# A change to a kernel

A Trainium2 kernel in raw Bass. Each change is traced through the code before it is run; then its result is given, and at the end why.

## The inputs

From the reference program:

~~~python
kernel_name = 'mk_gnn_resnorm_d2_gnn_r8_b1e5bc'
~~~

The reference program's inputs, by name, type and shape:

~~~text
x: float32 [6250, 128]
src: int32 [106250]
dst: int32 [106250]
edge_attr_64: float32 [106250, 64]
edge_weight: float32 [106250]
L0_gnn_w1: float32 [128, 128]
L0_gnn_w2: float32 [128, 128]
L0_gnn_a: float32 [1, 128]
L1_gnn_We1: float32 [64, 128]
L1_gnn_be1: float32 [128]
L1_gnn_We2: float32 [128, 128]
L1_gnn_be2: float32 [128]
L1_gnn_Wt: float32 [1, 128]
L1_gnn_bt: float32 [128]
L1_gnn_Wn1: float32 [256, 128]
L1_gnn_bn1: float32 [128]
L1_gnn_Wn2: float32 [128, 128]
L1_gnn_bn2: float32 [128]
~~~

## The kernel

This version passes the check below. Parts that the changes do not touch are left out, as marked.

~~~python
from contextlib import ExitStack
import concourse.bass as bass
from concourse import mybir
ALU = mybir.AluOpType
ACT = mybir.ActivationFunctionType
F32 = mybir.dt.float32
BF16 = mybir.dt.bfloat16
I32 = mybir.dt.int32
AX = mybir.AxisListType
P = 128
C = 128
NODES = 6250
EDGES = 106250
HEADS = 8
HC = C // HEADS
DC = HEADS + 1
EC = 64
NB = -(-NODES // P)
NCH = 7
# ... lines 20 to 26 stand in the diff
RG = 4
LASTQ = NQ - (NG - 1) * GQ
W = 64
NP = 6400
HALO = 2
BT = GT + 2 * HALO
NO_NODE = 30000
BIG = float(2 ** 100)
EPS = 1e-5
NT = -(-EDGES // P)
UB = 4
NU = NB // UB
# ... lines 39 to 45 stand in the diff
    if is_int(value) and value <= 0:
        return
    eng.wait_ge(sem, value)
def build(nc, x, src, dst, attr, ew, w1, w2, a, We1, be1, We2, be2, Wt, bt, Wn1, bn1, Wn2, bn2,
          hi_d, y_d, rel_d, scan_d, max_d, sum_d, agg_d, out):
    with ExitStack() as ctx:
        def sb(name, shape, dt=F32):
            return ctx.enter_context(nc.sbuf_tensor(name, shape, dt))
        def sem(name):
            return ctx.enter_context(nc.semaphore(name))
        T = sb("T", [P, 2 * NB, 3, C], BF16)
        acc = sb("acc", [P, 2, NP])
        L = sb("L", [P, RG, BT * HEADS])
        G = sb("G", [P, RG, GT * C])
        Dbc = sb("Dbc", [P, RG, GT * P], BF16)
        ohT = sb("ohT", [P, GQ, QE], BF16)
        oh = sb("oh", [P, GT * W])
        msg = sb("msg", [P, GT * C])
        V = sb("V", [P, GQ, QE])
        E = sb("E", [P, GQ, QE])
# ... lines 66 to 75 left out
        R64 = sb("R64", [P, NQ * 4])
        IDX = sb("IDX", [P, NQ * 4], I32)
        idx = sb("idx", [P, RG, GT], I32)
        baseR = sb("baseR", [1, NQ], I32)
        tabR = sb("tabR", [1, NQ], I32)
        ident = sb("ident", [P, P])
# ... lines 82 to 84 left out
        iotaF = sb("iotaF", [P, W])
# ... lines 86 to 88 left out
        cols = sb("cols", [P, 8])
        W12 = sb("W12", [P, 2 * C])
        wE1 = sb("wE1", [EC, C])
        wE2 = sb("wE2", [P, C])
        wN1 = sb("wN1", [P, 2, C])
        wN2 = sb("wN2", [P, C])
        bn1B = sb("bn1B", [P, C])
        bn2B = sb("bn2B", [P, C])
# ... lines 97 to 99 left out
        sd = sb("sd", [P, 2, NCH])
        rs = sb("rs", [P, 2, NCH])
        nm = sb("nm", [P, 2, NCH])
        rd = sb("rd", [P, NCH, HEADS])
        TF = T[:, :, :, :].rearrange("p b k c -> p (b k c)").bitcast(F32)
        xN = TF[:, 0:NB * C].rearrange("p (b c) -> p b c", b=NB)
# ... lines 106 to 128 stand in the diff
        DSTx = halves[:, 8 * NQ:12 * NQ].bitcast(I32)
        LG = acc[:, :, :].rearrange("p k n -> p (k n)")
        hiT, xR, oldR = G[:, 0, 0:C], G[:, 0, C:2 * C], G[:, 0, 2 * C:3 * C + DC]
        newR, R = G[:, 1, 0:C + DC], G[:, 1, 2 * C:3 * C + DC]
        Dc, same, apart = V[:, 0, 0:P], V[:, 0, P:2 * P], V[:, 0, 2 * P:3 * P]
        xRT, u3, uM, atT = V[:, 1, 0:P], V[:, 1, P:2 * P], V[:, 1, 2 * P:3 * P], V[0:EC, 1, 3 * P:4 * P]
# ... lines 135 to 142 left out
        CW = NCH * C
# ... lines 144 to 155 left out
        twS = G[:, 0, 0:QE]
        efS = G[:, 0, QE:2 * QE]
        zS = G[:, 1, 0:QE]
        hS = G[:, 1, QE:2 * QE]
        ohB = G[:, 2, 0:4 * W]
        accH = acc[:, 0, :]
        accD = acc[0:DC, 1, :]
        ps = [ctx.enter_context(nc.psum_tensor(f"ps{i}", [P, 512], F32)) for i in range(8)]
        s_w = sem("weights_loaded")
# ... lines 165 to 171 stand in the diff
        s_c = sem("constants_made")
        s_c2 = sem("constants_step")
        s_p = sem("prologue_vector_steps")
        s_xt = sem("x_transposed")
        s_xtc = sem("x_transposed_copied")
        s_hp = sem("hi_ready")
        s_hh = sem("hj_ready")
        s_hic = sem("hi_copied")
        s_h1 = sem("hj_first_parts")
        s_hr = sem("hj_remainders")
# ... lines 182 to 188 stand in the diff
        s_zero = sem("accumulators_cleared")
        s_idx = sem("indices_staged")
        s_g = [[sem(f"rows_gathered_{i}_{j}") for j in range(GQ)] for i in range(RG)]
# ... lines 192 to 229 left out
        s_flag = sem("edges_judged")
        s_odd_q = sem("oddities_found")
        s_odd_s = sem("oddities_summed")
# ... lines 233 to 277 left out
        def run_edges(eng, edge):
            for q in range(2 * RB):
                edge(q, q % RB, q // RB)
            with eng.Fori(2, NQ // RB - 1) as k:
                for r in range(RB):
                    edge(k * RB + r, r, k)
            for q in range(NQ - RB, NQ + 4):
# ... lines 285 to 339 stand in the diff
                first = max(b0 - 1, 0)
                sp.dma_start(T[W:P, 2 * first + 1:2 * b1 - 1:2, :, :],
# ... lines 342 to 348 stand in the diff
                             ).then_inc(s_pre["tables"], 16)
                sp.dma_start(sum_d.rearrange("(p b) c -> p (b c)", p=P), LG[:, 0:NB * (C + DC)]
                             ).then_inc(s_pre["tables"], 16)
                sp.wait_ge(s_2["turn"], NT + 1)
                with sp.Fori(0, NB) as b:
                    sp.wait_ge(s_2["back"], b + 1)
                    passed(sp, "sp")
                    sp.dma_start(oldR, sum_d[bass.ds(b * P, P), :]).then_inc(s_2["loaded"], 16)
                sp.wait_ge(s_2["back"], NB + 1)
# ... lines 358 to 372 left out
            def load_x(c):
# ... lines 374 to 376 left out
                b1 = min((c + 1) * NCH, FB)
                if b1 < (c + 1) * NCH:
                    sp.dma_start(xc[c % 2][0:NODES - FB * P, NCH - 1, :], x[FB * P:NODES, :]).then_inc(s_mx[c % 2], 16)
                sp.dma_start(xc[c % 2][:, 0:b1 - c * NCH, :],
                             x[c * CW:b1 * P, :].rearrange("(b p) c -> p b c", p=P)).then_inc(s_mx[c % 2], 16)
            load_x(0)
            load_x(1)
            for c in range(NC):
                load_x(c + 2)
# ... lines 386 to 392 stand in the diff
                def load_tile(t, n):
                    sp.wait_ge(s_3["turn"], t + 1)
                    passed(sp, "sp")
                    sp.dma_start(at0[0:n, :], attr[bass.ds(t * P, n), :]).then_inc(s_3["at"], 16)
                    sp.dma_start(ew0[:, 0:n], ew[bass.ds(t * P, n)].rearrange("(o e) -> o e", o=1)
                                 .to_broadcast([P, n])).then_inc(s_3["ew"], 16)
# ... lines 399 to 432 left out
            for c in range(NC):
                sp.wait_ge(s_f["x1"], c + 1)
                b1 = min((c + 1) * NCH, FB)
                sp.dma_start(out[c * CW:b1 * P, :].rearrange("(b p) c -> p b c", p=P),
                             yS[c % 2][:, 0:b1 - c * NCH, :]).then_inc(s_out[c % 2], 16)
            last = yS[(NC - 1) % 2]
# ... lines 439 to 442 left out
        def _(pool):
# ... lines 444 to 457 left out
                               pattern=[[1, P]], channel_multiplier=-HEADS).then_inc(s_c2, 1)
            pool.wait_ge(s_c2, 9)
            pool.affine_select(out=X16[:, :], in_=X16[:, :], compare_op=ALU.is_ge, fill=0.0, base=HEADS - 1,
# ... lines 461 to 471 stand in the diff
                                            ).then_inc(done, 16)
                def scattered(row, table, done):
                    pool.indirect_dma_start(out=table, out_offset=bass.IndirectOffsetOnAxis(ap=idx[:, 0, 1:2], axis=0),
                                            in_=row, in_offset=None).then_inc(done, 16)
                pool.wait_ge(s_pre["tables"], 32)
                pool.wait_ge(s_pre["rows"], 1)
# ... lines 478 to 501 left out
            with pool.Else():
                def step(g, s, n):
# ... lines 504 to 509 left out
                    for t in range(quads(f) * 4):
                        pool.indirect_dma_start(
                            out=G[:, s, t * C:(t + 1) * C], out_offset=None, in_=hi_d[:, :],
                            in_offset=bass.IndirectOffsetOnAxis(ap=idx[:, s, t:t + 1], axis=0)).then_inc(s_g[s][t // 4], 16)
# ... lines 514 to 520 stand in the diff
                                            ).then_inc(s_3["rows"], 16)
                pool.wait_ge(s_3["table"], 16)
                pool.sem_inc(s_3["turn"], 1)
                with pool.Fori(0, NT) as t:
# ... lines 525 to 534 left out
            with pool.Else():
                def gather_y(q, r):
# ... lines 537 to 539 left out
                    for t in range(4):
                        pool.indirect_dma_start(
                            out=Yb[:, r, t * C:(t + 1) * C], out_offset=None, in_=y_d[:, :],
                            in_offset=bass.IndirectOffsetOnAxis(ap=idx[:, r, t:t + 1], axis=0)).then_inc(s_gy[r], 16)
                for q in range(RB):
                    gather_y(q, q)
# ... lines 546 to 577 stand in the diff
                act.wait_ge(s_hr, unit + 1)
                act.activation(unit_of(unit, 1, blocks), hjr[:, r, 0:blocks, :], ACT.Copy).then_inc(s_h2, 1)
            def first_part(unit, r, blocks=UB):
                act.wait_ge(s_hh, unit + 1)
                act.activation(unit_of(unit, 0, blocks), HJ[r][:, 0:blocks * C].rearrange("p (b c) -> p b c", b=blocks),
                               ACT.Copy).then_inc(s_h1, 1)
            for r in range(4):
# ... lines 585 to 590 stand in the diff
                    second_part(4 * k + r - 1, (r - 1) % 4)
            first_part(NU, 0, 1)
# ... lines 593 to 599 stand in the diff
                    ins.then_inc(done, 1)
                with act.Fori(0, NT) as t:
                    act.wait_ge(s_1["turn"], t + 1)
                    stage_rows(t, (IDX, DSTi, DSTx), s_1["idx"])
                    act.wait_ge(s_1["xt"], t + 1)
                    act.activation(xRT, ps[0][:, 0:P], ACT.Copy).then_inc(s_1["xc"], 1)
                    act.wait_ge(s_1["u"], t + 1)
                    act.activation(u3, ps[2][:, 0:P], ACT.Copy, scale=0.3).then_inc(s_1["v"], 1)
                    act.wait_ge(s_1["log"], t + 1)
                    act.activation(LG[:, bass.ds(t * HEADS, HEADS)], ps[3][:, 0:HEADS], ACT.Copy).then_inc(s_1["lc"], 1)
# ... lines 610 to 667 left out
            for c in range(NC + 1):
                if c >= 1:
                    act.wait_ge(s_m["xT"], c)
                    need(act, s_m["y"], c - 1)
                    act.activation(x1T[:, 0:512], ps[2][:, :], ACT.Copy).then_inc(s_m["xTc"], 1)
                    act.activation(x1T[:, 512:CW], ps[3][:, 0:CW - 512], ACT.Copy).then_inc(s_m["xTc"], 1)
# ... lines 674 to 680 stand in the diff
                    act.activation(idx[:, 0, 1:2], DSTi[:, bass.ds(t, 1)], ACT.Copy).then_inc(s_3["idx"], 1)
                    act.wait_ge(s_3["h1"], t + 1)
                    act.activation(r1T, ps[2][:, 0:P], ACT.Relu, bias=cols[:, 1:2]).then_inc(s_3["r1"], 1)
                    act.wait_ge(s_3["ew"], 16 * (t + 1))
                    act.activation(twT, ew0, ACT.Sigmoid, bias=cols[:, 4:5], scale=cols[:, 3:4]).then_inc(s_3["tw"], 1)
                    act.wait_ge(s_3["zs"], t + 1)
                    act.activation(hR, zR, ACT.Relu).then_inc(s_3["h"], 1)
            with act.Else():
                def stage_b(q, r):
                    act.activation(idx[:, r, 0:4], IDX[:, bass.ds(q * 4, 4)], ACT.Copy).then_inc(s_b["idx"], 1)
                for q in range(RB):
                    stage_b(q, q)
                def edge(q, r, k):
# ... lines 694 to 706 left out
                    if h is not None:
                        act.wait_ge(s_b["h1"], h + 1)
                        need(act, s_b["ef"], h)
                        act.activation(r1S, ps[1][:, :], ACT.Relu, bias=cols[:, 1:2]).then_inc(s_b["r1"], 1)
# ... lines 711 to 716 left out
        def _(dve):
            steps = [0]
            def settled(ins):
# ... lines 720 to 770 stand in the diff
            settled(dve.tensor_scalar(tabR[:, :], baseR[:, :], -W, None, ALU.bitwise_and))
            dve.tensor_scalar(tabR[:, :], tabR[:, :], 3.0 * C / W, None, ALU.mult).then_inc(s_tab, 1)
            def remainder(unit, r, blocks=UB):
                dve.wait_ge(s_h1, unit + 1)
                hj = HJ[r][:, 0:blocks * C].rearrange("p (b c) -> p b c", b=blocks)
                dve.tensor_tensor(hjr[:, r, 0:blocks, :], hj, unit_of(unit, 0, blocks),
                                  ALU.subtract).then_inc(s_hr, 1)
            def third_part(unit, r, blocks=UB):
                dve.wait_ge(s_h2, unit + 1)
                dve.tensor_tensor(unit_of(unit, 2, blocks), hjr[:, r, 0:blocks, :], unit_of(unit, 1, blocks),
                                  ALU.subtract).then_inc(s_h3, 1)
# ... lines 782 to 789 left out
            remainder(NU, 0, 1)
            third_part(NU - 1, 3)
            third_part(NU, 0, 1)
            dve.wait_ge(s_sw, 16 * 6)
            dve.wait_ge(s_h3, NU + 1)
# ... lines 795 to 801 stand in the diff
                dve.memset(msg[:, 0:NB * HEADS], -1e30).then_inc(s_pre["fill"], 1)
                dve.memset(R[:, C:C + 1], 1.0)
                dve.wait_ge(s_pre["dst"], 1)
                settled(dve.tensor_tensor(DSTf.rearrange("p (q j) -> p q j", j=4),
                                          ps[0][:, 0:NQ].unsqueeze(2).to_broadcast([P, NQ, 4]),
                                          R64[:, :].rearrange("p (q j) -> p q j", j=4), ALU.add))
                settled(dve.tensor_scalar(DSTf, DSTf, float(NODES), None, ALU.min))
                dve.tensor_scalar(DSTx, DSTf, float(NODES - 1), None, ALU.min)
                dve.tensor_copy(DSTi, DSTf).then_inc(s_pre["rows"], 1)
# ... lines 811 to 815 left out
                with dve.Fori(0, NT) as t:
# ... lines 817 to 826 left out
                    for k in range(2):
                        ins = dve.tensor_tensor(LM[:, 4 * k:4 * k + 4, :],
# ... lines 829 to 855 left out
            with dve.Else():
# ... lines 857 to 864 left out
                def step(g, s, n):
# ... lines 866 to 874 left out
                    def add(j):
# ... lines 876 to 880 left out
                        w_ = acc[:, 0, bass.ds(base, W)]
                        dve.tensor_tensor(w_, AG[j % 2][:, 0:W], w_, ALU.add).then_inc(s_acc, 1)
                        w_ = accD[:, bass.ds(base, W)]
# ... lines 884 to 954 left out
            for c in range(NC + 2):
                if c < NC:
# ... lines 957 to 966 left out
                    for k, (b0, n) in enumerate(BANKS):
                        ins = dve.tensor_tensor(
# ... lines 969 to 977 left out
                if c >= 2:
                    dve.wait_ge(s_m["y"], c - 1)
                    need(dve, s_yw[c % 2], 16 * ((c - 2) // 2))
                    for k, (b0, n) in enumerate(BANKS):
                        ins = dve.tensor_tensor(yS[c % 2][:, b0:b0 + n, :],
# ... lines 983 to 987 left out
            def add_shares(b):
                dve.tensor_scalar(share, bn2B[:, :], count[:, bass.ds(b, 1)], None,
                                  ALU.mult).then_inc(s_share, 1)
                dve.wait_ge(s_share, b + 1)
                row = X1[:, bass.ds(b, 1), :].rearrange("p b c -> p (b c)")
                dve.scalar_tensor_tensor(out=row, in0=row, scalar=2.0, in1=share, op0=ALU.mult,
# ... lines 994 to 1000 stand in the diff
                    dve.wait_ge(s_3["t"], t + 1)
                    dve.tensor_copy(atT, ps[0][0:EC, 0:P]).then_inc(s_3["tc"], 1)
                    dve.wait_ge(s_3["ef"], t + 1)
                    dve.wait_ge(s_3["tw"], t + 1)
                    dve.scalar_tensor_tensor(out=efT, in0=ps[3][:, 0:P], scalar=cols[:, 2:3], in1=twT,
                                             op0=ALU.add, op1=ALU.mult).then_inc(s_3["efs"], 1)
                    dve.wait_ge(s_3["z"], t + 1)
                    dve.wait_ge(s_3["rows"], 32 * (t + 1))
                    dve.tensor_tensor(zR, ps[4][:, 0:C], hiT, ALU.add).then_inc(s_3["zs"], 1)
                    dve.wait_ge(s_3["sum"], t + 1)
                    dve.tensor_tensor(newR[:, 0:C], ps[5][:, 0:C], oldR[:, 0:C], ALU.add).then_inc(s_3["new"], 1)
# ... lines 1012 to 1019 left out
            with dve.Else():
                def edge(q, r, k):
                    g4, z, e = later(q, 4), later(q, 3), later(q, 2)
                    t = later(q, 0)
                    if g4 is not None:
# ... lines 1025 to 1027 left out
                        w_ = accH[:, bass.ds(base, W)]
# ... lines 1029 to 1058 left out
            for c in range(NC + 1):
                if c < NC:
                    dve.wait_ge(s_f["o"], c + 1)
                    need(dve, s_f["x1"], c - 1)
                    for k, (b0, n) in enumerate(BANKS):
                        ins = dve.tensor_tensor(
                            xs[c % 2][:, b0:b0 + n, :].rearrange("p b c -> p (b c)"),
                            X1[:, c * NCH + b0:c * NCH + b0 + n, :].rearrange("p b c -> p (b c)"),
                            ps[2 * (c % 2) + k][:, 0:n * C], ALU.add)
                    ins.then_inc(s_f["xs"], 1)
                    moments(c, s_f)
                    factors(c, s_f)
# ... lines 1071 to 1086 stand in the diff
                    c0 = b % UB * C
# ... lines 1088 to 1111 stand in the diff
                def turn_destination(t, S):
                    pe.wait_ge(S["dc"], t + 1)
                    passed(pe, "pe")
                    pe.transpose(ps[1][:, 0:P], Dc, ident[:, :]).then_inc(S["dt"], 1)
                with pe.Fori(0, NT) as t:
                    turn_destination(t, s_1)
                    pe.wait_ge(s_1["rows"], 48 * (t + 1))
                    passed(pe, "pe")
                    pe.transpose(ps[0][:, 0:P], xR, ident[:, :]).then_inc(s_1["xt"], 1)
# ... lines 1121 to 1147 left out
            with pe.Else():
                def step(g, s, n):
# ... lines 1150 to 1218 left out
                    if b is not None:
                        last = is_int(b) and b == NG - 1
# ... lines 1221 to 1241 left out
            for c in range(NC + 2):
# ... lines 1243 to 1249 left out
                if c >= 2:
                    pe.wait_ge(s_m["xTc"], 2 * (c - 1))
                    need(pe, s_m["ys"], c - 2)
                    for i in range(NCH):
                        ins = pe.matmul(bank(4, i), x1T[:, i * C:(i + 1) * C], wN1[:, 0, :], start=True, stop=True)
                    ins.then_inc(s_m["y"], 1)
                if 1 <= c <= NC:
                    pe.wait_ge(s_m["x1"], c)
                    need(pe, s_m["xTc"], 2 * (c - 1))
# ... lines 1259 to 1265 stand in the diff
                    passed(pe, "pe")
                    pe.transpose(ps[0][0:EC, 0:P], at0, ident[:, :]).then_inc(s_3["t"], 1)
                    pe.wait_ge(s_3["tc"], t + 1)
                    passed(pe, "pe")
                    pe.matmul(ps[2][:, 0:P], wE1[:, :], atT, start=True, stop=True).then_inc(s_3["h1"], 1)
                    pe.wait_ge(s_3["r1"], t + 1)
                    passed(pe, "pe")
                    pe.matmul(ps[3][:, 0:P], wE2[:, :], r1T, start=True, stop=True).then_inc(s_3["ef"], 1)
# ... lines 1274 to 1285 left out
            with pe.Else():
                def edge(q, r, k):
# ... lines 1288 to 1311 left out
                    if t is not None:
                        last = is_int(t) and t == NQ - 1
# ... lines 1314 to 1331 left out
def kernel(**inputs):
# ... lines 1333 to 1341 left out
    hi_d = nc.dram_tensor("hi_rows", (NB * P, C), F32, kind="Internal").ap()
    y_d = nc.dram_tensor("y_rows", (NB * P, C), F32, kind="Internal").ap()
    rel_d = nc.dram_tensor("block_destinations", (NQ * QE,), BF16, kind="Internal").ap()
    scan_d = nc.dram_tensor("scan_destinations", (HALO * P + NQ * QE + 16 * P,), F32, kind="Internal").ap()
# ... lines 1346 to 1352 left out
~~~

## The check

Each version is built for the chip and then run in the instruction-level simulator with its race detector on. The run must end, and the outputs must be finite and agree with the reference within bounds. A version can fail by a data race, a semaphore race, a deadlock, NaN or inf, wrong values, a read of memory that it has not written, or a refusal by the build. The simulator fills memory that was never written with NaN and refuses most reads of bytes that still belong to an earlier tile. The race detector takes semaphore waits and drains, with what follows from them, as order. Queue order serves between TensorE's matmuls and transposes, except in the row-tile case below; on another engine it does not order a compute instruction's write after an earlier compute instruction's read, whatever the distance. It also counts as data races, when nothing orders them, two engines on one PSUM bank and 32-partition quadrant, reads included; two matmuls from different row tiles of one tiling mode into one bank and quadrant; and two Pool instructions in which different Q7 cores both read or both write the same 16 partitions, the cores being counted from each operand's start partition. A wait on an engine's compute instruction covers its earlier compute instructions. Most reads of SBUF or PSUM bytes last written under another tensor's name are refused, padding included.

## Change 1, to the kernel above

~~~diff
--- before.py
+++ after.py
@@ -20,7 +20,8 @@
 NC = NB // NCH
 QE = 512
 NQ = -(-EDGES // QE)
-QP = NQ // 2
+QK = (P, NQ - P)
+QF = QK[1] // 16 * 16 - 16
 TAIL = EDGES - (NQ - 1) * QE
 GQ, GT = 3, 12
 NG = -(-NQ // GQ)
@@ -39,7 +40,7 @@
 HR = 3
 RB = 4
 assert NQ // RB - 3 == NB and NU * UB + 1 == NB and NU % HR == 0 and NU % 4 == 0
-assert NCH * NC == NB and 2 * QP == NQ and NQ % RB == 0
+assert NCH * NC == NB and NQ % RB == 0 and 16 <= QF < QK[1] <= P
 def is_int(v):
     return isinstance(v, int)
 def need(eng, sem, value):
@@ -106,23 +107,23 @@
         xT = acc[:, 0, :]
         oh2 = acc[:, 1, 0:2 * QE]
         hjr = acc[:, 1, 2 * QE:2 * QE + 4 * UB * C].rearrange("p (r b c) -> p r b c", r=4, b=UB)
-        D4i = G[0:QP, 0, 0:2 * QE].bitcast(I32).rearrange("p (k e) -> p k e", k=2)
-        S4i = G[0:QP, 1, 0:2 * QE].bitcast(I32).rearrange("p (k e) -> p k e", k=2)
-        D4 = G[0:QP, 2, 0:2 * QE].rearrange("p (k e) -> p k e", k=2)
-        S4 = msg[0:QP, 0:2 * QE].rearrange("p (k e) -> p k e", k=2)
-        DR = V[0:QP, 0:2, :]
-        DS = oh2[0:QP, 0:2 * QE].rearrange("p (k e) -> p k e", k=2)
-        P4i = E[0:QP, 0:2, :].bitcast(I32)
-        D128 = Dbc[0:QP, 0, 0:2 * QE].rearrange("p (k e) -> p k e", k=2)
-        B64i = sb("B64i", [QP, 2], I32)
-        B64 = sb("B64", [QP, 2])
+        D4i = G[:, 0, 0:2 * QE].bitcast(I32).rearrange("p (k e) -> p k e", k=2)
+        S4i = G[:, 1, 0:2 * QE].bitcast(I32).rearrange("p (k e) -> p k e", k=2)
+        D4 = G[:, 2, 0:2 * QE].rearrange("p (k e) -> p k e", k=2)
+        S4 = msg[:, 0:2 * QE].rearrange("p (k e) -> p k e", k=2)
+        DR = V[:, 0:2, :]
+        DS = oh2.rearrange("p (k e) -> p k e", k=2)
+        D128 = Dbc[:, 0, 0:2 * QE].rearrange("p (k e) -> p k e", k=2)
+        small = msg[:, 2 * QE + 16:2 * QE + 48]
+        odd = small[:, 0:16]
+        B64i, B64 = small[:, 16:18].bitcast(I32), small[:, 18:20]
+        PVi, PV = small[:, 20:22].bitcast(I32), small[:, 22:24]
         front = oh[0:HALO, 0:P]
         back = oh[0:16, P:2 * P]
-        hiS = G[:, 3, 0:HR * UB * C].rearrange("p (r b c) -> p r b c", r=HR, b=UB)
+        hiS = TF[:, NB * C:2 * NB * C].rearrange("p (b c) -> p b c", b=NB)
         share = oh[:, 0:C]
         count = link[:, 0:NB]
         unusual = sb("unusual", [1, 1], I32)
-        odd = sb("odd", [P, 4])
         halves = Dbc[:, :, :].rearrange("p s e -> p (s e)").bitcast(F32)
         DSTf = halves[:, 0:4 * NQ]
         DSTi = halves[:, 4 * NQ:8 * NQ].bitcast(I32)
@@ -165,7 +166,10 @@
         s_col = sem("columns_loaded")
         s_x = [sem(f"x_loaded_{c}") for c in range(NC)]
         s_fill = sem("fills_done")
-        s_e = sem("edge_lists_loaded")
+        s_fe = sem("edge_list_fills_done")
+        s_ed = sem("destinations_loaded")
+        s_es = sem("sources_loaded")
+        s_sc = sem("sources_converted")
         s_row = sem("base_row_loaded")
         s_own = sem("vector_steps")
         s_tab = sem("block_columns_made")
@@ -182,7 +186,7 @@
         s_h2 = sem("hj_second_parts")
         s_h3 = sem("hj_third_parts")
         s_odd = sem("odd_blocks_copied")
-        s_hw = [sem(f"hi_written_{i}") for i in range(HR)]
+        s_hw = sem("hi_written")
         s_et = sem("edge_lists_transposed")
         s_etc = sem("edge_lists_copied")
         s_sw = sem("scan_lists_written")
@@ -285,55 +289,29 @@
                 edge(q, q % RB, q // RB)
         @block.sync
         def _(sp):
-            sp.dma_start(W12[:, 0:C], w1).then_inc(s_w, 16)
-            sp.dma_start(W12[:, C:2 * C], w2).then_inc(s_w, 16)
             FB = NB - 1
             for c in range(NC):
                 b1 = min((c + 1) * NCH, FB)
                 sp.dma_start(xN[:, c * NCH:b1, :],
                              x[c * NCH * P:b1 * P, :].rearrange("(b p) c -> p b c", p=P)).then_inc(s_x[c], 16)
-            sp.wait_ge(s_fill, 10)
+            sp.wait_ge(s_fill, 6)
             sp.dma_start(xN[0:NODES - FB * P, FB, :], x[FB * P:NODES, :]).then_inc(s_x[NC - 1], 16)
-            for lst, t in ((dst, D4i), (src, S4i)):
-                sp.dma_start(t[:, 0, :], lst[0:QP * QE].rearrange("(p e) -> p e", e=QE)).then_inc(s_e, 16)
-                sp.dma_start(t[0:QP - 1, 1, :],
-                             lst[QP * QE:(NQ - 1) * QE].rearrange("(p e) -> p e", e=QE)).then_inc(s_e, 16)
-                sp.dma_start(t[QP - 1:QP, 1, 0:TAIL],
-                             lst[(NQ - 1) * QE:EDGES].rearrange("(p e) -> p e", p=1)).then_inc(s_e, 16)
-            sp.dma_start(P4i[0:1, 0, 1:QE], dst[0:QE - 1].rearrange("(p e) -> p e", p=1)).then_inc(s_e, 16)
-            sp.dma_start(P4i[1:QP, 0, :],
-                         dst[QE - 1:QP * QE - 1].rearrange("(p e) -> p e", e=QE)).then_inc(s_e, 16)
-            sp.dma_start(P4i[0:QP - 1, 1, :],
-                         dst[QP * QE - 1:(NQ - 1) * QE - 1].rearrange("(p e) -> p e", e=QE)).then_inc(s_e, 16)
-            sp.dma_start(P4i[QP - 1:QP, 1, 0:TAIL + 1],
-                         dst[(NQ - 1) * QE - 1:EDGES].rearrange("(p e) -> p e", p=1)).then_inc(s_e, 16)
-            sp.dma_start(baseR[:, :], dst[0:(NQ - 1) * QE + 1:QE].rearrange("(p q) -> p q", p=1)).then_inc(s_row, 16)
-            for i, v in enumerate((a.rearrange("o c -> (o c)"), be1, be2, Wt.rearrange("o c -> (o c)"), bt)):
-                sp.dma_start(cols[:, i:i + 1], v.rearrange("(c o) -> c o", o=1)).then_inc(s_col, 16)
-            sp.dma_start(wE1[:, :], We1).then_inc(s_col, 16)
-            sp.dma_start(wE2[:, :], We2).then_inc(s_col, 16)
-            sp.dma_start(wN1[:, :, :], Wn1.rearrange("(k p) c -> p k c", p=P)).then_inc(s_col, 16)
-            sp.dma_start(wN2[:, :], Wn2).then_inc(s_col, 16)
-            sp.dma_start(bn1B[:, :], bn1.rearrange("(o c) -> o c", o=1).to_broadcast([P, C])).then_inc(s_col, 16)
-            sp.dma_start(bn2B[:, :], bn2.rearrange("(o c) -> o c", o=1).to_broadcast([P, C])).then_inc(s_col, 16)
-            with sp.Fori(0, NU // HR) as k:
-                for r in range(HR):
-                    sp.wait_ge(s_hic, HR * k + r + 1)
-                    sp.dma_start(hi_d[bass.ds((k * HR + r) * UB * P, UB * P), :].rearrange("(b p) c -> p b c", p=P),
-                                 hiS[:, r, :, :]).then_inc(s_hw[r], 16)
-            sp.wait_ge(s_hic, NU + 1)
-            sp.dma_start(hi_d[(NB - 1) * P:NB * P, :], hiS[:, 0, 0, :]).then_inc(s_hw[0], 16)
+            for u in range(NU + 1):
+                b1 = min((u + 1) * UB, NB)
+                sp.wait_ge(s_hic, u + 1)
+                sp.dma_start(hi_d[u * UB * P:b1 * P, :].rearrange("(b p) c -> p b c", p=P),
+                             hiS[:, u * UB:b1, :]).then_inc(s_hw, 16)
             sp.wait_ge(s_p, 1)
             H0 = HALO * P
             sp.dma_start(scan_d[0:H0].rearrange("(p e) -> p e", e=P), front).then_inc(s_sw, 16)
             sp.dma_start(scan_d[H0 + NQ * QE:H0 + NQ * QE + 16 * P].rearrange("(p e) -> p e", e=P),
                          back).then_inc(s_sw, 16)
-            for k in range(2):
-                at = k * QP * QE
-                sp.dma_start(scan_d[H0 + at:H0 + at + QP * QE].rearrange("(p e) -> p e", e=QE),
-                             DS[:, k, :]).then_inc(s_sw, 16)
-                sp.dma_start(rel_d[at:at + QP * QE].rearrange("(p e) -> p e", e=QE),
-                             D128[:, k, :]).then_inc(s_sw, 16)
+            for k, rows in enumerate(QK):
+                at = k * P * QE
+                sp.dma_start(scan_d[H0 + at:H0 + at + rows * QE].rearrange("(p e) -> p e", e=QE),
+                             DS[0:rows, k, :]).then_inc(s_sw, 16)
+                sp.dma_start(rel_d[at:at + rows * QE].rearrange("(p e) -> p e", e=QE),
+                             D128[0:rows, k, :]).then_inc(s_sw, 16)
             for b0, b1, units in ((0, 4 * UB, 4), (4 * UB, 8 * UB, 8), (8 * UB, NB, NU + 1)):
                 sp.wait_ge(s_h3, units)
                 sp.dma_start(T[0:W, 2 * b0 + 1:2 * b1:2, :, :], T[W:P, 2 * b0:2 * b1:2, :, :]).then_inc(s_odd, 16)
@@ -342,7 +320,7 @@
                              T[0:W, 2 * first + 2:2 * b1:2, :, :]).then_inc(s_odd, 16)
             sp.wait_ge(s_sw, 16 * 6)
             sp.wait_ge(s_flag, 1)
-            with sp.If(sp.value_load(unusual[0:1, 0:1], min_val=0, max_val=4 * P) > 0):
+            with sp.If(sp.value_load(unusual[0:1, 0:1], min_val=0, max_val=1) > 0):
                 sp.wait_ge(s_pre["fill"], 1)
                 sp.wait_ge(s_zero, 2)
                 sp.dma_start(max_d.rearrange("(p b) h -> p (b h)", p=P), msg[:, 0:NB * HEADS]
@@ -386,7 +364,7 @@
                 sp.wait_ge(s_m["ys"], c + 1)
                 sp.dma_start(y_d[c * CW:(c + 1) * CW, :].rearrange("(b p) c -> p b c", p=P),
                              yS[c % 2]).then_inc(s_yw[c % 2], 16)
-            with sp.If(sp.value_load(unusual[0:1, 0:1], min_val=0, max_val=4 * P) > 0):
+            with sp.If(sp.value_load(unusual[0:1, 0:1], min_val=0, max_val=1) > 0):
                 sp.wait_ge(s_m["cl"], 1)
                 sp.dma_start(agg_d.rearrange("(p b) c -> p (b c)", p=P), accH[:, 0:NB * C]
                              ).then_inc(s_3["table"], 16)
@@ -461,11 +439,20 @@
                                pattern=[[-1, P]], channel_multiplier=HEADS).then_inc(s_c, 1)
             pool.affine_select(out=Aw[:, :], in_=Aw[:, :], compare_op=ALU.is_ge, fill=0.0, base=HC - 1,
                                pattern=[[HC, HEADS]], channel_multiplier=-1).then_inc(s_c, 1)
+            pool.dma_start(baseR[:, :], dst[0:(NQ - 1) * QE + 1:QE].rearrange("(p q) -> p q", p=1)).then_inc(s_row, 16)
+            for i, v in enumerate((a.rearrange("o c -> (o c)"), be1, be2, Wt.rearrange("o c -> (o c)"), bt)):
+                pool.dma_start(cols[:, i:i + 1], v.rearrange("(c o) -> c o", o=1)).then_inc(s_col, 16)
+            pool.wait_ge(s_es, 16 * 4)
+            pool.tensor_copy(S4[:, :, :], S4i).then_inc(s_sc, 1)
+            pool.dma_start(wE1[:, :], We1).then_inc(s_col, 16)
+            pool.dma_start(wE2[:, :], We2).then_inc(s_col, 16)
+            pool.dma_start(wN1[:, :, :], Wn1.rearrange("(k p) c -> p k c", p=P)).then_inc(s_col, 16)
+            pool.dma_start(wN2[:, :], Wn2).then_inc(s_col, 16)
+            pool.dma_start(bn1B[:, :], bn1.rearrange("(o c) -> o c", o=1).to_broadcast([P, C])).then_inc(s_col, 16)
+            pool.dma_start(bn2B[:, :], bn2.rearrange("(o c) -> o c", o=1).to_broadcast([P, C])).then_inc(s_col, 16)
             pool.wait_ge(s_flag, 1)
-            for i in range(HR):
-                pool.wait_ge(s_hw[i], 16 * (NU // HR + (i == 0)))
-            pool.wait_ge(s_etc, 4)
-            with pool.If(pool.value_load(unusual[0:1, 0:1], min_val=0, max_val=4 * P) > 0):
+            pool.wait_ge(s_hw, 16 * (NU + 1))
+            with pool.If(pool.value_load(unusual[0:1, 0:1], min_val=0, max_val=1) > 0):
                 def gathered(row, table, k, done):
                     pool.indirect_dma_start(out=row, out_offset=None, in_=table,
                                             in_offset=bass.IndirectOffsetOnAxis(ap=idx[:, 0, k:k + 1], axis=0)
@@ -514,7 +501,7 @@
                 run_steps(pool, step)
             pool.wait_ge(s_yw[0], 16 * ((NC + 1) // 2))
             pool.wait_ge(s_yw[1], 16 * (NC // 2))
-            with pool.If(pool.value_load(unusual[0:1, 0:1], min_val=0, max_val=4 * P) > 0):
+            with pool.If(pool.value_load(unusual[0:1, 0:1], min_val=0, max_val=1) > 0):
                 def gathered(row, table, k):
                     pool.indirect_dma_start(out=row, out_offset=None, in_=table,
                                             in_offset=bass.IndirectOffsetOnAxis(ap=idx[:, 0, k:k + 1], axis=0)
@@ -546,32 +533,48 @@
                 with pool.Fori(0, NQ // RB - 1) as k:
                     for r in range(RB):
                         gather_y(k * RB + RB + r, r)
-        HJ = [ps[5], ps[0], ps[1], ps[2]]
+        HJ = ps[0:4]
+        HI = ps[4:4 + HR]
+        def units_after(c):
+            return range(max(c - 1, 0) * NCH // UB, (c * NCH // UB if c < NC else NU + 1))
         U = ps[0:3]
         Lp, LTp, EXp, AG = ps[3], ps[4], ps[5], ps[6:8]
         shp = EXp[:, P:P + 2]
         @block.scalar
         def _(act):
-            for c in range(NC):
-                act.wait_ge(s_xt, c + 1)
-                for i, w_ in ((0, 4), (1, 3)):
-                    act.activation(xT[:, c * CW + i * 512:c * CW + i * 512 + w_ * P], ps[2 * (c % 2) + i][:, 0:w_ * P],
-                                   ACT.Copy).then_inc(s_xtc, 1)
-            def keep_hi(unit, r, k, blocks=UB):
-                act.wait_ge(s_hp, unit + 1)
-                need(act, s_hw[r], 16 * k)
-                act.activation(hiS[:, r, 0:blocks, :].rearrange("p b c -> p (b c)"), ps[2 + r][:, 0:blocks * C],
+            act.dma_start(D4i[:, 0, :], dst[0:P * QE].rearrange("(p e) -> p e", e=QE)).then_inc(s_ed, 16)
+            act.dma_start(S4i[:, 0, :], src[0:P * QE].rearrange("(p e) -> p e", e=QE)).then_inc(s_es, 16)
+            act.wait_ge(s_fe, 4)
+            for lst, t, done in ((dst, D4i, s_ed), (src, S4i, s_es)):
+                for p0, p1 in ((0, QF), (QF, QK[1] - 1)):
+                    act.dma_start(t[p0:p1, 1, :], lst[(P + p0) * QE:(P + p1) * QE].rearrange("(p e) -> p e", e=QE)
+                                  ).then_inc(done, 16)
+                act.dma_start(t[QK[1] - 1:QK[1], 1, 0:TAIL],
+                              lst[(NQ - 1) * QE:EDGES].rearrange("(p e) -> p e", p=1)).then_inc(done, 16)
+                if t is D4i:
+                    act.dma_start(PVi[1:P, 0:1], dst[QE - 1:(P - 1) * QE:QE].rearrange("(p o) -> p o", o=1)
+                                  ).then_inc(s_ed, 16)
+                    act.dma_start(PVi[0:QK[1], 1:2], dst[P * QE - 1:(NQ - 1) * QE:QE].rearrange("(p o) -> p o", o=1)
+                                  ).then_inc(s_ed, 16)
+                    act.dma_start(W12[:, 0:C], w1).then_inc(s_w, 16)
+            act.dma_start(W12[:, C:2 * C], w2).then_inc(s_w, 16)
+            def keep_hi(u):
+                b0, b1 = u * UB, min((u + 1) * UB, NB)
+                act.wait_ge(s_hp, u + 1)
+                act.activation(hiS[:, b0:b1, :].rearrange("p b c -> p (b c)"), HI[u % HR][:, 0:(b1 - b0) * C],
                                ACT.Copy).then_inc(s_hic, 1)
-            for u in range(HR):
-                keep_hi(u, u, 0)
-            with act.Fori(1, NU // HR) as k:
-                for r in range(HR):
-                    keep_hi(HR * k + r, r, k)
-            keep_hi(NU, 0, NU // HR, 1)
+            for c in range(NC + 1):
+                if c < NC:
+                    act.wait_ge(s_xt, c + 1)
+                    for i, w_ in ((0, 4), (1, 3)):
+                        act.activation(xT[:, c * CW + i * 512:c * CW + i * 512 + w_ * P],
+                                       ps[2 * (c % 2) + i][:, 0:w_ * P], ACT.Copy).then_inc(s_xtc, 1)
+                for u in units_after(c):
+                    keep_hi(u)
             def stage_idx(f, s):
                 cnt = quads(f) * 4
                 act.activation(idx[:, s, 0:cnt], IDX[:, bass.ds(f * GT, cnt)], ACT.Copy).then_inc(s_idx, 1)
-            act.wait_ge(s_etc, 4)
+            act.wait_ge(s_etc, 2)
             for f in range(RG):
                 stage_idx(f, f)
             def second_part(unit, r, blocks=UB):
@@ -585,6 +588,7 @@
                 first_part(r, r)
                 if r:
                     second_part(r - 1, r - 1)
+            act.wait_ge(s_hw, 16 * (NU + 1))
             with act.Fori(1, NU // 4) as k:
                 for r in range(4):
                     first_part(4 * k + r, r)
@@ -593,7 +597,7 @@
             second_part(NU - 1, 3)
             second_part(NU, 0, 1)
             act.wait_ge(s_flag, 1)
-            with act.If(act.value_load(unusual[0:1, 0:1], min_val=0, max_val=4 * P) > 0):
+            with act.If(act.value_load(unusual[0:1, 0:1], min_val=0, max_val=1) > 0):
                 def stage_rows(t, lists, done):
                     for k, rows in enumerate(lists):
                         ins = act.activation(idx[:, 0, k:k + 1], rows[:, bass.ds(t, 1)], ACT.Copy)
@@ -674,7 +678,7 @@
                 if c < NC:
                     deviation(c, s_m)
                     scale_rows(c, s_m, xs[c % 2], X1[:, c * NCH:(c + 1) * NCH, :])
-            with act.If(act.value_load(unusual[0:1, 0:1], min_val=0, max_val=4 * P) > 0):
+            with act.If(act.value_load(unusual[0:1, 0:1], min_val=0, max_val=1) > 0):
                 with act.Fori(0, NT) as t:
                     act.wait_ge(s_3["turn"], t + 1)
                     act.activation(idx[:, 0, 0:1], IDX[:, bass.ds(t, 1)], ACT.Copy)
@@ -720,51 +724,55 @@
                 steps[0] += 1
                 ins.then_inc(s_own, 1)
                 dve.wait_ge(s_own, steps[0])
+            dve.memset(PVi[:, :], NO_NODE).then_inc(s_fe, 1)
+            dve.memset(D4i[:, 1, :], NO_NODE).then_inc(s_fe, 1)
+            dve.memset(S4i[:, 1, :], 0).then_inc(s_fe, 1)
+            dve.wait_ge(s_fe, 1)
+            dve.memset(PVi[0:1, 0:1], -1).then_inc(s_fe, 1)
             dve.memset(xN[:, NB - 1, :], 0.0).then_inc(s_fill, 1)
-            settled(dve.memset(P4i[:, :, :], NO_NODE))
-            dve.memset(D4i[:, 1, :], NO_NODE).then_inc(s_fill, 1)
-            dve.memset(S4i[:, 1, :], 0).then_inc(s_fill, 1)
-            dve.memset(P4i[0:1, 0, 0:1], -1).then_inc(s_fill, 1)
             dve.memset(T[W:P, 2 * NB - 1, :, :], 0.0).then_inc(s_fill, 1)
             dve.memset(front, -1.0).then_inc(s_fill, 1)
             dve.memset(back, -1.0).then_inc(s_fill, 1)
             dve.memset(xT[:, NB * C:NP], 0.0).then_inc(s_fill, 1)
-            dve.memset(L[:, :, :], 0.0).then_inc(s_fill, 1)
+            dve.memset(L[:, :, :], 0.0)
             dve.memset(EXs[:, :, 0:1], 1.0).then_inc(s_fill, 1)
             dve.wait_ge(s_c, 5)
             dve.wait_ge(s_c2, 7)
             dve.tensor_copy(iotaF[:, :], iotaI[:, :])
             dve.tensor_copy(pF[:, :], pI[:, :])
-            dve.wait_ge(s_e, 16 * 10)
-            dve.tensor_copy(D4[:, :, :], D4i)
-            dve.tensor_copy(S4[:, :, :], S4i)
+            dve.wait_ge(s_ed, 16 * 6)
+            dve.tensor_copy(PV[:, :], PVi[:, :])
+            settled(dve.tensor_copy(D4[:, :, :], D4i))
+            dve.tensor_tensor(DS[:, :, 1:QE], D4[:, :, 0:QE - 1], D4[:, :, 1:QE], ALU.subtract)
+            settled(dve.tensor_tensor(DS[:, :, 0:1], PV[:, :].unsqueeze(2), D4[:, :, 0:1], ALU.subtract))
+            dve.tensor_reduce(odd[:, 14:15], DS.rearrange("p k e -> p (k e)"), AX.X, ALU.max)
+            for k in range(2):
+                ins = dve.tensor_scalar(DR[:, k, :], D4[:, k, :], D4[:, k, 0:1], None, ALU.subtract)
+            settled(ins)
+            last = msg[:, 2 * QE:2 * QE + 2].unsqueeze(2)
+            equal = msg[:, 2 * QE + 2:2 * QE + 10].rearrange("p (k t) -> p k t", k=2)
+            dve.tensor_scalar(odd[:, 0:1], odd[:, 14:15], 0.0, None, ALU.is_gt)
+            dve.tensor_scalar(odd[:, 1:3].unsqueeze(2), DR[:, :, TAIL - 1:TAIL], float(W - 1), None, ALU.is_gt)
+            dve.tensor_scalar(last, DR[:, :, QE - 1:QE], float(W - 1), None, ALU.is_gt)
+            settled(dve.tensor_tensor(equal, D4[:, :, 0:QE:P], D4[:, :, P - 1:QE:P], ALU.is_equal))
+            dve.scalar_tensor_tensor(out=odd[:, 3:5].unsqueeze(2), in0=D4[:, :, QE - 1:QE], scalar=float(NO_NODE),
+                                     in1=last, op0=ALU.is_lt, op1=ALU.mult)
+            settled(dve.scalar_tensor_tensor(out=odd[:, 5:13].rearrange("p (k t) -> p k t", k=2),
+                                             in0=D4[:, :, 0:QE:P], scalar=float(NO_NODE), in1=equal,
+                                             op0=ALU.is_lt, op1=ALU.mult))
+            dve.tensor_reduce(odd[:, 13:14], odd[:, 0:13], AX.X, ALU.add).then_inc(s_odd_q, 1)
             settled(dve.tensor_scalar(B64i[:, :], D4i[:, :, 0], -W, None, ALU.bitwise_and))
             settled(dve.tensor_copy(B64[:, :], B64i[:, :]))
             for k in range(2):
-                dve.tensor_scalar(D128[:, k, :], D4[:, k, :], B64[:, k:k + 1], None, ALU.subtract)
-                dve.tensor_scalar(DR[:, k, :], D4[:, k, :], D4[:, k, 0:1], None, ALU.subtract)
-            dve.tensor_tensor(DS, P4i, D4i, ALU.subtract).then_inc(s_p, 1)
-            dve.wait_ge(s_p, 1)
-            dve.tensor_reduce(odd[0:QP, 0:1], DS.rearrange("p k e -> p (k e)"), AX.X, ALU.max)
-            seen = P4i.bitcast(F32)
-            settled(dve.scalar_tensor_tensor(out=seen, in0=D4, scalar=float(NO_NODE), in1=DR,
-                                             op0=ALU.is_lt, op1=ALU.mult))
-            dve.tensor_reduce(odd[0:QP, 1:2], seen.rearrange("p k e -> p (k e)"), AX.X, ALU.max)
-            ends = msg[0:QP, 2 * QE:2 * QE + 8].rearrange("p (k t) -> p k t", k=2)
-            settled(dve.tensor_tensor(ends, D4[:, :, 0:QE:P], D4[:, :, P - 1:QE:P], ALU.is_equal))
-            settled(dve.scalar_tensor_tensor(out=ends, in0=D4[:, :, 0:QE:P], scalar=float(NO_NODE), in1=ends,
-                                             op0=ALU.is_lt, op1=ALU.mult))
-            settled(dve.tensor_reduce(odd[0:QP, 2:3], ends.rearrange("p k t -> p (k t)"), AX.X, ALU.max))
-            dve.tensor_scalar(odd[0:QP, 0:1], odd[0:QP, 0:1], 0.0, None, ALU.is_gt)
-            settled(dve.tensor_scalar(odd[0:QP, 1:2], odd[0:QP, 1:2], float(W - 1), None, ALU.is_gt))
-            dve.tensor_reduce(odd[0:QP, 3:4], odd[0:QP, 0:3], AX.X, ALU.add).then_inc(s_odd_q, 1)
+                ins = dve.tensor_scalar(D128[:, k, :], D4[:, k, :], B64[:, k:k + 1], None, ALU.subtract)
+            ins.then_inc(s_p, 1)
             dve.wait_ge(s_odd_s, 1)
-            dve.tensor_copy(unusual[:, :], ps[5][0:1, 0:1]).then_inc(s_flag, 1)
+            dve.tensor_scalar(unusual[:, :], ps[7][0:1, 0:1], 1.0, None, ALU.min).then_inc(s_flag, 1)
             for i in range(4):
                 lst, k = i // 2, i % 2
-                to = (IDX, R64)[lst][:, k * QP * 4:(k + 1) * QP * 4].rearrange("p (q j) -> p j q", j=4)
+                to = (IDX, R64)[lst][:, k * P * 4:(k * P + QK[k]) * 4].rearrange("p (q j) -> p j q", j=4)
                 dve.wait_ge(s_et, i + 1)
-                dve.tensor_copy(to, ps[6 + i % 2][:, 0:4 * QP].rearrange("p (j q) -> p j q", j=4)).then_inc(s_etc, 1)
+                dve.tensor_copy(to, ps[7][:, 0:4 * QK[k]].rearrange("p (j q) -> p j q", j=4)).then_inc(s_etc, 1)
             dve.wait_ge(s_col, 16 * 11)
             dve.tensor_scalar(Aw[:, :], Aw[:, :], cols[:, 0:1], None, ALU.mult)
             dve.wait_ge(s_row, 16)
@@ -795,7 +803,7 @@
             dve.wait_ge(s_hh, NU + 1)
             dve.memset(acc[:, 0, :], 0.0).then_inc(s_zero, 1)
             dve.wait_ge(s_flag, 1)
-            with dve.If(dve.value_load(unusual[0:1, 0:1], min_val=0, max_val=4 * P) > 0):
+            with dve.If(dve.value_load(unusual[0:1, 0:1], min_val=0, max_val=1) > 0):
                 dve.memset(acc[:, 1, :], 0.0).then_inc(s_zero, 1)
                 dve.memset(ones, 1.0).then_inc(s_pre["ones"], 1)
                 dve.tensor_copy(baseF, baseR[:, :]).then_inc(s_pre["base"], 1)
@@ -994,7 +1002,7 @@
                                          op1=ALU.add).then_inc(s_x2, 1)
             dve.memset(accH, 0.0).then_inc(s_m["cl"], 1)
             dve.wait_ge(s_m["cl"], 1)
-            with dve.If(dve.value_load(unusual[0:1, 0:1], min_val=0, max_val=4 * P) > 0):
+            with dve.If(dve.value_load(unusual[0:1, 0:1], min_val=0, max_val=1) > 0):
                 with dve.Fori(0, NT) as t:
                     spread_destination(t, s_3)
                     dve.tensor_scalar(same, ps[1][:, 0:P], Dc[:, 0:1], None, ALU.is_equal).then_inc(s_3["same"], 1)
@@ -1071,16 +1079,6 @@
         @block.tensor
         def _(pe):
             pe.wait_ge(s_c, 5)
-            for c in range(NC):
-                pe.wait_ge(s_x[c], 16 * (1 + (c == NC - 1)))
-                need(pe, s_xtc, 2 * (c - 1))
-                for i in range(NCH):
-                    ins = pe.transpose(ps[2 * (c % 2) + i // 4][:, (i % 4) * P:(i % 4 + 1) * P],
-                                       xN[:, c * NCH + i, :], ident[:, :])
-                ins.then_inc(s_xt, 1)
-            pe.wait_ge(s_xtc, 2 * NC)
-            pe.wait_ge(s_fill, 10)
-            pe.wait_ge(s_w, 32)
             def project(unit, banks, turns, half, copied, done):
                 need(pe, copied, unit - turns + 1)
                 for b in range(unit * UB, min((unit + 1) * UB, NB)):
@@ -1088,24 +1086,41 @@
                     ins = pe.matmul(banks[unit % turns][:, c0:c0 + C], xT[:, b * C:(b + 1) * C],
                                     W12[:, half * C:(half + 1) * C], start=True, stop=True)
                 ins.then_inc(done, 1)
-            for u in range(NU + 1):
-                project(u, ps[2:2 + HR], HR, 0, s_hic, s_hp)
-            pe.wait_ge(s_odd_q, 1)
-            pe.matmul(ps[5][0:1, 0:1], odd[0:QP, 3:4], iotaF[0:QP, 1:2], start=True, stop=True).then_inc(s_odd_s, 1)
-            for i in range(4):
+            def turn_list(i):
                 lst, k = i // 2, i % 2
-                need(pe, s_etc, i - 1)
                 for j in range(4):
-                    ins = pe.transpose(ps[6 + i % 2][:, j * QP:(j + 1) * QP],
-                                       (S4, DR)[lst][:, k, j * P:(j + 1) * P], ident[0:QP, 0:QP])
+                    ins = pe.transpose(ps[7][:, j * QK[k]:(j + 1) * QK[k]],
+                                       (S4, DR)[lst][0:QK[k], k, j * P:(j + 1) * P], ident[0:QK[k], 0:QK[k]])
                 ins.then_inc(s_et, 1)
+            for c in range(NC + 1):
+                if c < NC:
+                    pe.wait_ge(s_x[c], 16 * (1 + (c == NC - 1)))
+                    need(pe, s_xtc, 2 * (c - 1))
+                    for i in range(NCH):
+                        ins = pe.transpose(ps[2 * (c % 2) + i // 4][:, (i % 4) * P:(i % 4 + 1) * P],
+                                           xN[:, c * NCH + i, :], ident[:, :])
+                    ins.then_inc(s_xt, 1)
+                for u in units_after(c):
+                    if u == 0:
+                        pe.wait_ge(s_w, 16)
+                    pe.wait_ge(s_xtc, 2 * ((min((u + 1) * UB, NB) - 1) // NCH + 1))
+                    project(u, HI, HR, 0, s_hic, s_hp)
+                if c == NC - 2:
+                    pe.wait_ge(s_odd_q, 1)
+                    pe.matmul(ps[7][0:1, 0:1], odd[:, 13:14], iotaF[:, 1:2], start=True, stop=True).then_inc(s_odd_s, 1)
+                if c == NC - 1:
+                    pe.wait_ge(s_sc, 1)
+                    pe.wait_ge(s_flag, 1)
+                    turn_list(0)
+            pe.wait_ge(s_w, 32)
+            for i in range(1, 4):
+                pe.wait_ge(s_etc, i)
+                turn_list(i)
             pe.wait_ge(s_flag, 1)
             for u in range(NU + 1):
-                if u == 3:
-                    pe.wait_ge(s_hic, NU + 1)
                 project(u, HJ, 4, 1, s_hr, s_hh)
             pe.wait_ge(s_hr, NU + 1)
-            with pe.If(pe.value_load(unusual[0:1, 0:1], min_val=0, max_val=4 * P) > 0):
+            with pe.If(pe.value_load(unusual[0:1, 0:1], min_val=0, max_val=1) > 0):
                 pe.wait_ge(s_pre["ones"], 1)
                 pe.wait_ge(s_pre["base"], 1)
                 pe.matmul(ps[0][:, 0:NQ], ones, baseF, start=True, stop=True).then_inc(s_pre["dst"], 1)
@@ -1259,7 +1274,7 @@
                     for i in range(NCH):
                         ins = pe.transpose(bank(2, i), X1[:, (c - 1) * NCH + i, :], ident[:, :])
                     ins.then_inc(s_m["xT"], 1)
-            with pe.If(pe.value_load(unusual[0:1, 0:1], min_val=0, max_val=4 * P) > 0):
+            with pe.If(pe.value_load(unusual[0:1, 0:1], min_val=0, max_val=1) > 0):
                 with pe.Fori(0, NT) as t:
                     turn_destination(t, s_3)
                     pe.wait_ge(s_3["at"], 16 * (t + 1))
~~~

### Trace

1. Hunks in order:
 - Constants: NQ = ceil(106250/512) = 208, QK = (128, 80), QF = 64, TAIL = 266.
 - Aliases: D4i, S4i and D4 stay in G0 to G2 and S4 stays in msg, all now 128 partitions. `small` is msg[1040:1072] and hiS moves to TF[6272:12544].
 - Semaphores: s_fe, s_ed, s_es, s_sc are new, and s_hw is now one semaphore.
 - SP: loses the weight and list loads, waits s_fill 6, writes hi_d by unit.
 - Value loads: `max_val=1`.
 - Pool: loads baseR, cols and the late weights, and converts S4i.
 - HJ = ps[0:4], HI = ps[4:7].
 - ACT: issues list loads and w1/w2, interleaves keep_hi with the xT copies, waits s_etc 2, and later s_hw 208.
 - DVE: new oddity test, clamped flag, lists read from ps[7].
 - PE: interleaves transposes, projections, the flag matmul and turn_list. s_w is waited at 16, later at 32.

2. List extents. Column 0 takes 128*512 elements. Column 1 takes rows 0..63 and 64..78, ending at 207*512 = 105984, then 266 in row 79. `dst[QE - 1:(P - 1) * QE:QE]` runs 511..65023, 127 values for PVi[1:128]. `dst[P * QE - 1:(NQ - 1) * QE:QE]` runs from 65535, 80 values. The remaining PVi rows hold NO_NODE by memset.

3. Do the DMAs race the memsets? Four DVE increments of s_fe precede them: PVi, D4i, S4i and PVi[0,0]. ACT waits 4 before column 1 and PVi. Column 0 of both lists is disjoint from the memsets. The overlapping PVi memset follows `dve.wait_ge(s_fe, 1)`. Closed.

4. Totals. s_ed: 1 + 2 + 1 + 2 = 6 DMAs, waited at 96. s_es: 1 + 2 + 1 = 4, waited at 64. s_col: 5 + 4 + 2 = 11, waited at 176. s_sw: 2 + 4 = 6, waited at 96. s_hw: 13 units, waited at 208. s_fill: xN, T, front, back, xT, EXs = 6, as SP waits. Each of these DMA semaphores, at the printed waits, is waited only at its full total.

5. s_w has two producers. ACT issues `act.dma_start(W12[:, 0:C], w1).then_inc(s_w, 16)` in the dst pass. After the src loads it issues `act.dma_start(W12[:, C:2 * C], w2).then_inc(s_w, 16)`. The src pass contains three dma_starts and no wait, so w2 may be in flight with w1. PE, before unit 0, has `pe.wait_ge(s_w, 16)` and then reads `W12[:, half * C:(half + 1) * C]` with half = 0, which w1 writes. Can w2's increments meet that wait? The final value is 32, so 16 is a partial count over two DMAs. The Trainium skill's DMA page says that completion is not FIFO per issuing engine, and that two DMAs in flight sharing one semaphore can let a wait pass before the first has landed. Nothing holds w2 back until w1 is complete or PE has waited. The later `pe.wait_ge(s_w, 32)` comes after all HI projections. In the old code the only s_w wait was 32, at the total. This suspicion stays open as a fault: the wait at 16 can be met by w2's increments or a mixture.

6. Could other waits order w1 before unit 0? PE passes s_c, s_x[0], s_x[1] and s_xtc ≥ 2. The x loads are SP DMAs. s_xtc follows ACT's issue of both weight DMAs in program order, which gives issue and no completion. In fact both are issued before the first xT copy, so both can be outstanding when PE waits. s_ed and s_es do not count s_w.

7. Unit schedule. units_after gives c=0 none, 1:{0}, 2:{1,2}, 3:{3,4}, 4:{5,6}, 5:{7}, 6:{8,9}, 7:{10,11,12}. Unit 0 needs s_xtc 2. Unit 3 needs blocks 12..15, s_xtc 6, given by ACT's c=2 copies, and s_hic 1 from ACT at c=1. Unit 12 needs s_xtc 14 and s_hic 10. ACT's order matches, so no cycle.

8. Cycle through the flag? At c=5 PE waits s_odd_q; DVE reaches it from s_ed, s_c and s_c2. The PE matmul gives s_odd_s and DVE gives s_flag. At c=6 PE waits s_sc, from Pool after s_es. turn_list(1..3) wait s_etc 1, 2, 3. ACT waits s_etc 2 only after its last keep_hi, and PE reaches turn_list(1) without it. SP's hi writes need only s_hic and precede its s_p wait. No deadlock in the printed lines.

9. PSUM. Transposes use ps0..3, projections ps4..6, lists and flag ps7. The flag value in ps7 is read before s_flag, and turn_list(0) waits it. Each later list waits for the preceding DVE read. HJ reuses ps0..3 after s_xtc 14, waited at unit 12. No bank conflict appears.

10. hiS under T. One T block entry pair is 2*192 = 384 fp32. Units 0..3 write blocks 0..15, up to 6144, below 6272. Units from 4 on follow `act.wait_ge(s_hw, 16 * (NU + 1))`, and the DVE third part follows ACT through s_h2. SP's first odd copies end below column 6144 too. No overlap with unread hi rows.

11. DVE chain. D4 and PV are settled before the differences; DS, DR, `last`, `equal` and odd[0:13] are each followed by a settled instruction before dependent reads. `last` and `equal` lie at msg 1024..1033, clear of S4 and `small`. D128 uses settled B64, and s_p follows both copies. Padding rows give differences of 0 and the is_lt factor removes NO_NODE rows.

12. Pool's S4i read against gathers into G1: gathers need staged indices, hence s_etc 2, hence turn_list(0), hence s_sc. The wait before the gather stands in lines left out, otherwise the chain holds.

13. Weighing. Layout, counts and queue order hold elsewhere. The partial wait on s_w is present on every schedule, since both weight DMAs are unordered and PE waits for half their sum. The possible early read of W12[:, 0:C] is its consequence; the ambiguous wait comes first. The forecast is a semaphore race at `pe.wait_ge(s_w, 16)`.

Verdict before the run: it fails with a semaphore race (chance of passing: 22 in 100).

### Result

The version failed with a semaphore race.

~~~text
SemaphoreRace: PE (I-5410) waits for semaphore $100 weights_loaded >= 16, which can be met by Activation (I-1312) (incremented it to 16) and also by Activation (I-1316) (incremented it to 32): on hardware the wait may pass after either.
~~~

## Trying a fix

Step 5 found this fault. Activation's I-1312 is the w1 load (to 16), I-1316 the w2 load (to 32), and PE's I-5410 is `pe.wait_ge(s_w, 16)` before unit 0. The repair must order w2's increments after w1's completion; a wait on ACT between them needs no new semaphore.

~~~diff
--- before.py
+++ after.py
@@ -558,4 +558,5 @@
                                   ).then_inc(s_ed, 16)
                     act.dma_start(W12[:, 0:C], w1).then_inc(s_w, 16)
+            act.wait_ge(s_w, 16)
             act.dma_start(W12[:, C:2 * C], w2).then_inc(s_w, 16)
             def keep_hi(u):
~~~

ACT issues w2 only once w1's full 16 has arrived, so PE's wait at 16 counts w1 alone and its wait at 32 counts both. W1's load is already issued before the new wait and depends on nothing from PE, so no cycle arises. The other new DMA semaphores are waited at their totals. The remaining risk is a second fault in the reordered prologue or reused buffers that this race hid. Chance of passing: 77 in 100.

The patched version passed the check.

The pass confirms the race named in step 5 and shows no second fault in the simulator; the patched version was not run on a chip. The wait cures the fault but adds more order than needed: w2's load may no longer overlap w1's, and ACT's stream stands still until w1 has landed. Counting w2 on a semaphore of its own, with PE's later wait moved to it, would keep that overlap. So the order that the try said the repair must make is only one cure; on the shared semaphore, w2's increments ordered after PE's wait at 16 would be safe too.

## Why change 1 failed

The Trainium skill's DMA page gives the rule: completion is not FIFO per issuing engine, and two DMAs in flight on one semaphore can together fill a count before the first has landed. Before the change the full total, `pe.wait_ge(s_w, 32)`, stood ahead of every projection. By the same page a chip could be harmed too: unit 0 could multiply by w1 bytes not yet landed. That is not run.

The trace in hindsight. The forecast was right, by the real cause. Step 5 decided it, and step 6 held that no other wait orders w1. Step 2 has one false phrase: "The remaining PVi rows hold NO_NODE by memset". Row 0 of column 0 holds -1, from `dve.memset(PVi[0:1, 0:1], -1)`; step 3 names that memset. Step 12 rested partly on a left-out wait before the gathers. Step 10 took `unit_of` from its use, as its definition is not printed. The patched version keeps the rest of the change, so its pass settles the doubts of steps 7 to 12 for the simulator only.

To carry over. When a change splits one full-total wait over several DMAs into an early partial wait and a later full one, check whether DMAs not needed yet share that semaphore without being ordered after the early wait or after the increments that it counts.
